# A change to a kernel

A Trainium2 kernel in raw Bass. Each change is traced through the code before it is run; then its result is given, and at the end why.

## The inputs

From the reference program:

~~~python
kernel_name = 'mk_adj_preln_d2_adj_r2_4a18cd'
_drawn_inputs = setup_inputs
def setup_inputs(seed: int=0):
    np.random.seed(seed)
    _w = jnp.asarray
    def _rec_inputs():
        import jax
        import jax.numpy as jnp
        _gk = jax.random.key(seed)
        x = -0.0005207 + 1.001 * jax.random.normal(jax.random.fold_in(_gk, 1), (2048, 256), jnp.float32)
        _w = (1.0 + jnp.arange(2048, dtype=jnp.float32)) ** (-0.5)
        _w = _w / _w.mean()
        _pij = jnp.clip(0.0078125 * _w[:, None] * _w[None, :], 0.0, 1.0)
        _a = jax.random.uniform(jax.random.fold_in(_gk, 2), (2048, 2048)) < _pij
        _af = _a.astype(jnp.float32)
        adj = _af
        return (x, adj)
    x, adj = _rec_inputs()
    def _L0_gnn_setup():
        import jax, jax.numpy as jnp
        import numpy as np
        N = 2048
        INPUT_DIM = 256
        KEY_DIM = 64
        OUT_DIM = 256
        N_HEADS = 8
        IDENTITY_BIAS = 0.01
        MASK_VAL = 1e+16
        def _xavier(key, shape, gain=np.sqrt(2.0)):
            std = gain * np.sqrt(2.0 / (shape[-2] + shape[-1]))
            return jax.random.normal(key, shape, dtype=jnp.float32) * np.float32(std)
        key = jax.random.key(seed)
        kx, ka, kk, kq, kv, ko = jax.random.split(key, 6)
        node_matrix = jax.random.normal(kx, (N, INPUT_DIM), dtype=jnp.float32)
        adjacency_matrix = jax.random.bernoulli(ka, 0.01, (N, N)).astype(jnp.float32)
        Wks = _xavier(kk, (N_HEADS, INPUT_DIM, KEY_DIM))
        Wqs = _xavier(kq, (N_HEADS, INPUT_DIM, KEY_DIM))
        Wvs = _xavier(kv, (N_HEADS, INPUT_DIM, KEY_DIM))
        Wo = _xavier(ko, (N_HEADS, KEY_DIM, OUT_DIM))
        return {'node_matrix': node_matrix, 'adjacency_matrix': adjacency_matrix, 'Wks': Wks, 'Wqs': Wqs, 'Wvs': Wvs, 'Wo': Wo}
    _L0_gnn_all = _L0_gnn_setup()
    _L0_gnn_in = {k: v for k, v in _L0_gnn_all.items() if k in ('Wks', 'Wqs', 'Wvs', 'Wo')}
    del _L0_gnn_all
    def _L1_gnn_setup():
        import jax, jax.numpy as jnp
        import numpy as np
        EPS = 1e-08
        key = jax.random.key(seed)
        k1, k2, k3, k4 = jax.random.split(key, 4)
        N, IN, OUT = (4096, 256, 256)
        x = jax.random.normal(k1, (N, IN), dtype=jnp.float32)
        adj = jax.random.uniform(k2, (N, N), dtype=jnp.float32)
        W = jax.random.normal(k3, (OUT, IN), dtype=jnp.float32) * (1.0 / np.sqrt(IN))
        b = jax.random.normal(k4, (OUT,), dtype=jnp.float32) * 0.01
        return {'x': x, 'adj': adj, 'W': W, 'b': b}
    _L1_gnn_all = _L1_gnn_setup()
    _L1_gnn_in = {k: v for k, v in _L1_gnn_all.items() if k in ('W', 'b')}
    del _L1_gnn_all
    return {'x': x, 'adj': adj, 'L0_gnn_Wks': _L0_gnn_in['Wks'], 'L0_gnn_Wqs': _L0_gnn_in['Wqs'], 'L0_gnn_Wvs': _L0_gnn_in['Wvs'], 'L0_gnn_Wo': _L0_gnn_in['Wo'], 'L1_gnn_W': _L1_gnn_in['W'], 'L1_gnn_b': _L1_gnn_in['b']}
def setup_inputs(seed=0):
    import zlib
    import numpy as np
    out = dict(_drawn_inputs(seed))
    spreads = {}
    factors = {'L1_gnn_b': 8.0}
    for name, (base, spread) in spreads.items():
        noise = np.random.default_rng([zlib.crc32(name.encode()), seed]).standard_normal(out[name].shape)
        drawn = base * np.exp(spread * noise) if base else spread * noise
        out[name] = jnp.asarray(drawn.astype(out[name].dtype))
    for name, factor in factors.items():
        out[name] = (out[name] * factor).astype(out[name].dtype)
    return out
~~~

## The kernel

This version passes the check below. Parts that the changes do not touch are left out, as marked.

~~~python
import concourse.bass as bass
from concourse import mybir
from contextlib import ExitStack
LAG = 3
LAG_BUFS = 4
LEAD = 3
PIECES = (1.3, 1.3, 0.65, 0.65)
AHEAD = (1.3, 7.8, 14.3, 20.8)
SPACING = 0.99
def place_jobs(jobs, steps):
    places, at = [], 0.0
    for _ in range(steps):
        for piece in PIECES:
            at += piece
            places.append(at)
    rest = (at - AHEAD[-1] - 3.0) / (len(jobs) - len(AHEAD)) * SPACING
    out, p = [[] for _ in places], 0
    for n, job in enumerate(jobs):
        want = AHEAD[n] if n < len(AHEAD) else AHEAD[-1] + 3.0 + (n - len(AHEAD)) * rest
        while places[p] < want - 1e-6:
            p += 1
        out[p].append(job)
    return out
def aux_jobs(blocks, tiles_per_block, halves):
    jobs = [("proj", 0), ("proj", 1), ("value", 0)]
    rows = []
    for a in range(blocks * tiles_per_block * halves):
        jobs.append(("max", a))
        if (a + 1) % (2 * tiles_per_block * halves) == 0:
            rows.append((a + 2, (a + 1) // (2 * tiles_per_block * halves) - 1))
        if rows and a == rows[0][0]:
            jobs.append(("crow", rows.pop(0)[1]))
    assert [b for _, b in rows] == [blocks // 2 - 1]
    return jobs
def adj_preln_kernel(nc, x, adj, Wks, Wqs, Wvs, Wo, W1, b1, out):
# ... lines 36 to 38 left out
    ALU = mybir.AluOpType
    ACT = mybir.ActivationFunctionType
    N, D = x.shape
    H, _, KD = Wqs.shape
    P = 128
    NT = N // P
    KT = D // P
    HK = H * KD
    CT = HK // P
    QB = 512
    NB = N // QB
    TB = QB // P
    MP = NT // 2
    ST = NB * MP
    HALF = 1024
    LN_EPS, DEG_EPS = 1e-5, 1e-8
    BIG = float(2 ** 53)
    MASK_STEP, DIAG_EPS = mask_constants()
    WS = 64.0
    VW = 2 * KD + 1
    JOBS = aux_jobs(NB, TB, N // HALF)
    NJ = len(JOBS) + 1
    POS = {job: i for i, job in enumerate(JOBS)}
    CROW_LAST = ("crow", NB // 2 - 1)
    PERIOD = JOBS[:LEAD] + [CROW_LAST] + JOBS[LEAD:]
    def job(h, kind, i):
        if (kind, i) == CROW_LAST:
            return (h + 1) * NJ + (LEAD - 1 if not (isinstance(h, int) and h == H - 1) else -1)
        n = POS[(kind, i)]
        if isinstance(h, int) and h == 0:
            return n
        return h * NJ + n - (n < LEAD)
    at_slot = place_jobs(PERIOD, ST)
    def pool_step(s):
        return s % 2 == 1
    def lo_count(h, s):
        mine = sum(pool_step(k) for k in range(s + 1))
        total = sum(pool_step(k) for k in range(ST))
        return h * (ST - total) + (s + 1 - mine), h * total + mine
    adj_rows = adj.rearrange("(t p) m -> t p m", p=P)
    x_rows = x.rearrange("(t p) d -> p t d", p=P)
    out_rows = out.rearrange("(t p) d -> p t d", p=P)
    mask_dram = nc.dram_tensor("mask_rows", (NT, P, N), bf16, kind="Internal").ap()
    ctx = ExitStack()
    with ctx:
        def sb(name, shape, dt):
            return ctx.enter_context(nc.sbuf_tensor(name, shape, dt))
        def pb(name, shape, dt):
            return ctx.enter_context(nc.psum_tensor(name, shape, dt))
        def sem(name):
            return ctx.enter_context(nc.semaphore(name))
        mask_T = sb("mask_T", [P, NT, N], bf16)
        mask_row = sb("mask_row", [P, 2, N], bf16)
        packs = sb("packs", [P, 2, 4, N], fp16)
# ... lines 93 to 98 left out
        work = sb("work", [P, 6 * 1024], fp32)
        heads_out = sb("heads_out", [P, NT, HK], fp32)
        junk = sb("junk", [P, HALF], bf16)
        id32 = sb("id32", [P, P], fp32)
        id16 = sb("id16", [P, P], fp16)
        idb = sb("idb", [P, P], bf16)
        mask_id = sb("mask_id", [P, P], fp16)
        diag_floor = sb("diag_floor", [P, P], bf16)
# ... lines 107 to 109 left out
        o_sum = sb("o_sum", [P, TB, KD], fp32)
# ... lines 111 to 118 left out
        deg = sb("deg", [P, NT], fp32)
        deg_root = sb("deg_root", [P, NT], fp32)
        dis = sb("dis", [P, NT], fp32)
        adj_diag = sb("adj_diag", [P, NT], fp32)
        def kA(p): return packs[:, p, 0, :]
        def kB(p): return packs[:, p, 1, :]
        def qA(p): return packs[:, p, 2, :]
        def qB(p): return packs[:, p, 3, :]
        def prob(s): return work[:, 1024 * (s % 2):1024 * (s % 2) + 1024]
        def prob_hi(s): return work[:, 2048 + 512 * (s % LAG_BUFS):2560 + 512 * (s % LAG_BUFS)].bitcast(fp16)
        def prob_lo(s): return work[:, 4096 + 512 * (s % LAG_BUFS):4608 + 512 * (s % LAG_BUFS)].bitcast(fp16)
        x_in = work[:, 0:NT * D].rearrange("p (t d) -> p t d", d=D)
        early = mask_T[:, :, :].rearrange("p t q -> p (t q)").bitcast(fp32)
        h_in = early[:, 0:NT * D].rearrange("p (t d) -> p t d", d=D)
        o = NT * D
        wqk_in = early[:, o:o + KT * HK * 2].rearrange("p (t h c) -> p t h c", t=KT, h=H)
        o += KT * HK * 2
        wv_in = early[:, o:o + KT * HK].rearrange("p (t c) -> p t c", t=KT)
        NA = 3
        rows_in = heads_out[:, :, :].rearrange("p t c -> p (t c)")[:, 0:NA * N]\
            .rearrange("p (b m) -> p b m", b=NA)
        deg_junk = heads_out[:, :, :].rearrange("p t c -> p (t c)")[:, NA * N:NA * N + N // 2].bitcast(bf16)
        late = wqk[:, :, :, :, :].rearrange("p a t h c -> p (a t h c)").bitcast(fp32)
        wo = late[:, 0:CT * D].rearrange("p (c d) -> p c d", d=D)
        w1_in = late[:, CT * D:(CT + KT) * D].rearrange("p (t d) -> p t d", d=D)
        bias = late[:, (CT + KT) * D:(CT + KT + 1) * D]
        w1T = wv[:, :, :, :].rearrange("p a t c -> p (a t c)").bitcast(fp32)[:, 0:KT * D]\
            .rearrange("p (t d) -> p t d", d=D)
        x2 = packs[:, 0, :, :].rearrange("p a n -> p (a n)").bitcast(fp32)\
            .rearrange("p (t d) -> p t d", d=D)
        g_split = hT[:, :, :, :].rearrange("p a b n -> p (a b n)")\
            .rearrange("p (t a d) -> p t a d", a=2, d=D)
        def ot_sb(t): return work[:, 2048 + 512 * (t % 2):2560 + 512 * (t % 2)]
        def g_f(g): return work[:, 1024 * (g % 2):1024 * (g % 2) + 1024]
        def agg_sb(b): return work[:, 1024 * (b % 2):1024 * (b % 2) + 1024]
        scores_ps = [pb(f"scores_ps{i}", [P, 2, QB], fp32) for i in range(2)]
        aux_ps = pb("aux_ps", [P, 2, QB], fp32)
        acc_ps = pb("acc_ps", [P, 2, QB], fp32)
        acc = acc_ps[:, :, :].rearrange("p b (j c) -> p (b j) c", c=QB // 2)
        aux_flat = aux_ps[:, :, :].rearrange("p b c -> p (b c)")
        def sc_flat(i): return scores_ps[i % 2][:, :, :].rearrange("p b c -> p (b c)")
        def sc_bf(i): return sc_flat(i).bitcast(bf16)
        x_loaded = sem("x_loaded")
        w_loaded = sem("w_loaded")
        late_loaded = sem("late_loaded")
        rows_loaded = [sem(f"rows_loaded{i}") for i in range(NA)]
        mask_loaded = [sem(f"mask_loaded{i}") for i in range(2)]
        mask_stored = [sem(f"mask_stored{i}") for i in range(2)]
        x_again = sem("x_again")
        out_stored = sem("out_stored")
        consts = sem("consts")
        order_dve = sem("order_dve")
        order_pool = sem("order_pool")
        order_act = sem("order_act")
        var_ready = sem("var_ready")
# ... lines 174 to 176 left out
        tr_done = sem("tr_done")
        tr_hi = sem("tr_hi")
        tr_used = sem("tr_used")
        w_split = sem("w_split")
        w1_tr = sem("w1_tr")
        w1_used = sem("w1_used")
        deg_done = sem("deg_done")
        mask_built = sem("mask_built")
        maskT_filled = sem("maskT_filled")
        maskT_used = sem("maskT_used")
        aux_ready = sem("aux_ready")
        aux_done = sem("aux_done")
        packs_ready = sem("packs_ready")
        c_ready = sem("c_ready")
        proj_begun = sem("proj_begun")
        max_begun = sem("max_begun")
        scores_ready = sem("scores_ready")
        exp_done = sem("exp_done")
        hi_done = sem("hi_done")
        lo_dve = sem("lo_dve")
        lo_pool = sem("lo_pool")
# ... lines 198 to 211 left out
        y_done = sem("y_done")
        y_ready = sem("y_ready")
        block = ctx.enter_context(nc.Block())
        NC = 5
        @block.sync
        def _(sp):
            sp.dma_start(x_in, x_rows).then_inc(x_loaded, 16)
            for t in range(KT):
                for src, c in ((Wqs, 0), (Wks, KD)):
                    sp.dma_start(wqk_in[:, t, :, c:c + KD],
                                 src[:, t * P:(t + 1) * P, :].rearrange("h p k -> p h k")).then_inc(w_loaded, 16)
                sp.dma_start(wv_in[:, t, :].rearrange("p (h k) -> p h k", h=H),
                             Wvs[:, t * P:(t + 1) * P, :].rearrange("h p k -> p h k")).then_inc(w_loaded, 16)
            def store_mask(t):
                sp.wait_ge(mask_built, t + 1)
                sp.dma_start(mask_dram[t], mask_row[:, t % 2, :]).then_inc(mask_stored[t % 2], 16)
            for t in range(NT):
                if t >= NA:
                    sp.wait_ge(deg_done, t - NA + 1)
                    sp.wait_ge(mask_built, t - NA + 1)
                sp.dma_start(rows_in[:, t % NA, :], adj_rows[t]).then_inc(rows_loaded[t % NA], 16)
                if t >= 2:
                    store_mask(t - 2)
            store_mask(NT - 2)
            store_mask(NT - 1)
            for i in range(2):
                sp.wait_ge(mask_stored[i], 16 * (NT // 2))
            sp.wait_ge(maskT_filled, NT)
            def mask_rows(h):
                for t in range(NT):
                    last = job(h, "max", 2 * t - 3) if t >= 2 else job(h - 1, "max", 2 * (NT + t) - 3)
                    sp.wait_ge(aux_done, last + 1)
                    sp.dma_start(mask_row[:, t % 2, :], mask_dram[t]).then_inc(mask_loaded[t % 2], 16)
            mask_rows(1)
            with sp.Fori(0, (H - 2) // 2) as i:
                mask_rows(2 * i + 2)
                mask_rows(2 * i + 3)
            sp.wait_ge(scores_ready, (H - 1) * ST)
            sp.dma_start(x2, x_rows).then_inc(x_again, 16)
            sp.wait_ge(aux_done, job(H - 1, "max", 0) + 1)
            sp.dma_start(wo, Wo.rearrange("h k d -> (h k) d").rearrange("(c p) d -> p c d", p=P))\
                .then_inc(late_loaded, 16)
            sp.dma_start(w1_in, W1.rearrange("(t p) d -> p t d", p=P)).then_inc(late_loaded, 16)
            sp.dma_start(bias, b1.rearrange("(a d) -> a d", a=1).to_broadcast([P, D])).then_inc(late_loaded, 16)
            for t in range(NT):
                sp.wait_ge(y_ready, t + 1)
                sp.dma_start(out_rows[:, t, :], x2[:, t, :]).then_inc(out_stored, 16)
            sp.wait_ge(out_stored, 16 * NT)
        @block.gpsimd
        def _(pool):
            g = nc.gpsimd
            g.memset(id32[:, :], 0.0).then_inc(order_pool, 1)
            g.memset(diag_floor[:, :], -BIG).then_inc(order_pool, 1)
            pool.wait_ge(order_pool, 2)
            g.affine_select(out=id32[:, :], in_=id32[:, :], compare_op=ALU.not_equal, fill=1.0,
                            base=0, pattern=[[-1, P]], channel_multiplier=1).then_inc(consts, 1)
            g.affine_select(out=diag_floor[:, :], in_=diag_floor[:, :], compare_op=ALU.not_equal,
                            fill=DIAG_EPS, base=0, pattern=[[-1, P]], channel_multiplier=1).then_inc(consts, 1)
            pool.wait_ge(consts, 2)
            g.tensor_copy(id16[:, :], id32[:, :]).then_inc(consts, 1)
            g.tensor_copy(idb[:, :], id32[:, :]).then_inc(consts, 1)
            g.tensor_scalar(mask_id[:, :], id32[:, :], MASK_STEP, None, ALU.mult).then_inc(consts, 1)
            def low_parts(h):
                for s in range(ST):
                    if pool_step(s):
                        pool.wait_ge(hi_done, h * ST + s + 1)
                        g.tensor_tensor(prob_lo(s), prob(s), prob_hi(s), ALU.subtract).then_inc(lo_pool, 1)
            low_parts(0)
            with pool.Fori(0, (H - 2) // 2) as i:
                low_parts(2 * i + 1)
                low_parts(2 * i + 2)
            low_parts(H - 1)
            pool.wait_ge(late_loaded, 48)
            for b in range(NB):
                pool.wait_ge(g_norm, b + 1)
                rows = x2[:, b * TB:(b + 1) * TB, :]
                g.tensor_tensor(rows, rows, bias.rearrange("p (o d) -> p o d", o=1).to_broadcast([P, TB, D]),
                                ALU.add).then_inc(x2b_ready, 1)
        @block.scalar
        def _(act):
            a = nc.scalar
            act.wait_ge(var_ready, 1)
            a.activation(root[:, :], ve[:, :], ACT.Sqrt).then_inc(root_ready, 1)
            act.wait_ge(rstd_ready, 1)
            for t in range(NT):
                last = a.activation(h_in[:, t, :], x_in[:, t, :], ACT.Relu,
                                    bias=shift[:, t:t + 1], scale=rstd[:, t:t + 1])
                if t % 8 == 7:
                    last.then_inc(norm_done, 1)
            for g in range(2 * KT):
                half, t = g // KT, g % KT
                act.wait_ge(tr_done, g + 1)
                a.activation(hT[:, 0, t, half * HALF:(half + 1) * HALF], sc_flat(g), ACT.Copy).then_inc(tr_hi, 1)
            for t in range(NT):
                act.wait_ge(rows_loaded[t % NA], 16 * (t // NA + 1))
                if t >= 1:
                    act.wait_ge(deg_done, t)
                a.activation(deg_junk, rows_in[:, t % NA, :], ACT.Copy, accum_out=deg[:, t:t + 1]).then_inc(deg_done, 1)
                act.wait_ge(maskT_filled, t + 1)
                a.activation(mask_T[:, :, t * P:(t + 1) * P], sc_bf(t).rearrange("p (m q) -> p m q", q=P),
                             ACT.Copy).then_inc(maskT_used, 1)
            def probabilities(h, first):
                for s in range(ST):
                    n = h * ST + s
                    act.wait_ge(scores_ready, n + 1)
                    if not first or s >= 2:
                        ps = s - 2 if s >= 2 else s - 2 + ST
                        dve_n, pool_n = lo_count(h if s >= 2 else h - 1, ps)
                        if pool_step(ps):
                            act.wait_ge(lo_pool, pool_n)
                        else:
                            act.wait_ge(lo_dve, dve_n)
                    a.activation(prob(s), sc_flat(s), ACT.Exp).then_inc(exp_done, 1)
                    if not first or s >= LAG_BUFS:
                        act.wait_ge(pv_done, n - LAG_BUFS + 1)
                    act.wait_ge(exp_done, n + 1)
                    a.activation(prob_hi(s), prob(s), ACT.Copy).then_inc(hi_done, 1)
            probabilities(0, True)
            with act.Fori(0, (H - 2) // 2) as i:
                probabilities(2 * i + 1, False)
                probabilities(2 * i + 2, False)
            probabilities(H - 1, False)
            act.wait_ge(var_ready, 2)
            a.activation(deg_root[:, :], dis[:, :], ACT.Sqrt).then_inc(root_ready, 1)
            act.wait_ge(pv_done, H * ST)
            act.wait_ge(w1_tr, 1)
            a.activation(w1T.rearrange("p a b -> p (a b)"), scores_ps[0][:, 1, :], ACT.Copy).then_inc(w1_used, 1)
            for t in range(NT):
                act.wait_ge(ot_filled, t + 1)
                if t >= 2:
                    act.wait_ge(wo_done, t - 1)
                a.activation(ot_sb(t), scores_ps[t % 2][:, 0, :], ACT.Copy).then_inc(ot_ready, 1)
                if t % TB == TB - 1:
                    b = t // TB
                    act.wait_ge(var_ready, 3 + b)
                    a.activation(root[:, b * TB:t + 1], ve[:, b * TB:t + 1], ACT.Sqrt).then_inc(root_ready, 1)
                if t % TB == 2 and t > TB or t == NT - 1:
                    for b in ([t // TB - 1] if t < NT - 1 else [NB - 1]):
                        act.wait_ge(rstd_ready, 2 + b)
                        if b >= 2:
                            act.wait_ge(g_ready, b - 1)
                        for u in range(TB):
                            k = b * TB + u
                            last = a.activation(g_f(b)[:, u * D:(u + 1) * D], x2[:, k, :], ACT.Relu,
                                                bias=shift[:, k:k + 1], scale=rstd[:, k:k + 1])
                        last.then_inc(g_norm, 1)
                        act.wait_ge(g_norm, b + 1)
                        a.activation(g_split[:, b * TB:(b + 1) * TB, 0, :],
                                     g_f(b).rearrange("p (t d) -> p t d", d=D), ACT.Copy).then_inc(g_hi, 1)
            for b in range(NB):
                act.wait_ge(agg_done, b + 1)
                if b < 2:
                    act.wait_ge(g_ready, NB)
                else:
                    act.wait_ge(y_done, TB * (b - 1))
                a.activation(agg_sb(b), sc_flat(b), ACT.Copy).then_inc(agg_ready, 1)
        @block.vector
        def _(dve):
            v = nc.vector
            chain = {"base": 0, "n": 0}
            def link(ins):
                chain["n"] += 1
                return ins.then_inc(order_dve, 1)
            def settle():
                dve.wait_ge(order_dve, chain["base"] + chain["n"])
            def newton_rsqrt(y, r, value, w):
                link(v.reciprocal(y, r))
                settle()
                link(v.tensor_tensor(w, y, y, ALU.mult))
                settle()
                link(v.tensor_tensor(w, w, value, ALU.mult))
                settle()
                link(v.tensor_scalar(w, w, -0.5, 1.5, ALU.mult, ALU.add))
                settle()
                link(v.tensor_tensor(y, y, w, ALU.mult))
                settle()
            for p in range(2):
                link(v.memset(packs[64:65, p, 1, :], -1.0))
                link(v.memset(values[:, p, :, 2 * KD:VW], 1.0))
            dve.wait_ge(x_loaded, 16)
            for t in range(NT):
                link(v.bn_stats(stats[:, t, :], x_in[:, t, :]))
            settle()
            for t in range(NT):
                link(v.bn_aggr(mv[:, t, :], stats[:, t, :]))
            settle()
            v.tensor_scalar(ve[:, :], mv[:, :, 1], LN_EPS, None, ALU.add).then_inc(var_ready, 1)
            dve.wait_ge(root_ready, 1)
            newton_rsqrt(rstd[:, :], root[:, :], ve[:, :], newton[:, :])
            v.scalar_tensor_tensor(out=shift[:, :], in0=mv[:, :, 0], scalar=-1.0, in1=rstd[:, :],
                                   op0=ALU.mult, op1=ALU.mult).then_inc(rstd_ready, 1)
            dve.wait_ge(w_loaded, 16 * 3 * KT)
            for src, dst, q in ((wqk_in[:, :, :, 0:KD], wqk[:, :, :, :, 0:KD], True),
                                (wqk_in[:, :, :, KD:2 * KD], wqk[:, :, :, :, KD:2 * KD], False),
# ... lines 406 to 419 left out
            def drain(h, kind, i, par, in_loop, masks_here=False):
                n = job(h, kind, i)
                if kind == "proj":
                    dve.wait_ge(aux_ready, n + 1)
                    link(v.tensor_scalar(split_hi[:, :], aux_flat, 1.0 / WS, None, ALU.mult))
                    settle()
                    ins = v.scalar_tensor_tensor(out=split_lo[:, :], in0=aux_flat, scalar=1.0 / WS,
                                                 in1=split_hi[:, :], op0=ALU.mult, op1=ALU.subtract)
                    ins.then_inc(aux_done, 1)
                    cols = slice(i * HALF, (i + 1) * HALF)
                    dve.wait_ge(aux_done, n + 1)
                    if in_loop and i == 0 and not (isinstance(h, int) and h == 1):
                        dve.wait_ge(scores_ready, (h - 1) * ST)
                    v.tensor_copy(kA(par)[0:64, cols], split_hi[64:128, :])
                    v.tensor_copy(kA(par)[64:128, cols], split_hi[64:128, :])
                    v.tensor_copy(qA(par)[0:64, cols], split_hi[0:64, :])
                    v.tensor_copy(qA(par)[64:128, cols], split_lo[0:64, :])
                    v.tensor_copy(qB(par)[0:64, cols], split_hi[0:64, :])
                    v.tensor_copy(kB(par)[0:64, cols], split_lo[64:128, :]).then_inc(packs_ready, 1)
                    dve.wait_ge(packs_ready, 2 * h + i + 1)
                elif kind == "value":
                    vals = values[:, par, :, :]
                    src = aux_flat.rearrange("p (m k) -> p m k", k=KD)
                    if in_loop and not (isinstance(h, int) and h == 1):
                        dve.wait_ge(pv_done, (h - 1) * ST)
                    dve.wait_ge(aux_ready, n + 1)
                    link(v.tensor_scalar(vals[:, :, KD:2 * KD], src, 1.0 / WS, None, ALU.mult))
                    settle()
                    v.scalar_tensor_tensor(out=vals[:, :, 0:KD], in0=src, scalar=1.0 / WS,
                                           in1=vals[:, :, KD:2 * KD], op0=ALU.mult, op1=ALU.subtract)\
                        .then_inc(aux_done, 1)
                elif kind == "max":
                    t, half = i // 2, i % 2
                    if not masks_here and half == 0:
                        dve.wait_ge(mask_loaded[t % 2], 16 * ((h - 1) * (NT // 2) + t // 2 + 1))
                    dve.wait_ge(aux_ready, n + 1)
                    if in_loop:
                        dve.sem_inc(max_begun, 1)
                    v.tensor_tensor_reduce(out=junk[:, :], in0=aux_flat,
                                           in1=mask_row[:, t % 2, half * HALF:(half + 1) * HALF],
                                           scale=1.0, scalar=-3e38, op0=ALU.add, op1=ALU.max,
                                           accum_out=cmax[:, par, t, half:half + 1]).then_inc(aux_done, 1)
                    if i % (4 * TB) == 4 * TB - 1:
                        tiles = slice(i // (4 * TB) * 2 * TB, (i // (4 * TB) + 1) * 2 * TB)
                        dve.wait_ge(aux_done, n + 1)
                        v.tensor_tensor(c16[:, par, tiles], cmax[:, par, tiles, 0], cmax[:, par, tiles, 1],
                                        ALU.max).then_inc(c_ready, 1)
                else:
                    dve.wait_ge(aux_ready, n + 1)
                    v.tensor_copy(qB(par)[64:65, i * HALF:(i + 1) * HALF], aux_flat[0:1, :]).then_inc(aux_done, 1)
            for kind, i in JOBS[0:3]:
                drain(0, kind, i, 0, False)
            dve.wait_ge(consts, NC)
            def build_mask(t):
                diag = slice(t * P, (t + 1) * P)
                dve.wait_ge(rows_loaded[t % NA], 16 * (t // NA + 1))
                link(v.tensor_tensor_reduce(out=o_sum[:, 0:P // KD, :].rearrange("p t k -> p (t k)"), in0=rows_in[:, t % NA, diag], in1=id32[:, :],
                                            scale=1.0, scalar=0.0, op0=ALU.mult, op1=ALU.add,
                                            accum_out=adj_diag[:, t:t + 1]))
                if t >= 2:
                    dve.wait_ge(mask_stored[t % 2], 16 * (t // 2))
                    dve.wait_ge(maskT_filled, t - 1)
                    dve.wait_ge(aux_done, job(0, "max", 2 * t - 3) + 1)
                link(v.tensor_scalar(mask_row[:, t % 2, :], rows_in[:, t % NA, :], -1.0, BIG, ALU.add, ALU.mult))
                settle()
                v.tensor_tensor(mask_row[:, t % 2, diag], mask_row[:, t % 2, diag], diag_floor[:, :],
                                ALU.max).then_inc(mask_built, 1)
            queue = list(JOBS[3:])
            for t in range(NT + 1):
                if t < NT:
                    build_mask(t)
                while t >= 1 and queue and (queue[0][0] == "crow" or queue[0][1] < 2 * t):
                    kind, i = queue.pop(0)
                    if kind == "max" and i % 2 == 0:
                        dve.wait_ge(mask_built, i // 2 + 1)
                    drain(0, kind, i, 0, False, masks_here=True)
            def evacuate(h, b):
                settle()
                link(v.reciprocal(o_rec[:, :], acc[:, :, 2 * KD]))
                link(v.tensor_copy(o_lo[:, :, :], acc[:, :, 0:KD]))
                settle()
                v.tensor_tensor(o_sum[:, :, :], acc[:, :, KD:2 * KD], o_lo[:, :, :], ALU.add).then_inc(acc_used, 1)
                dve.wait_ge(acc_used, NB * h + b + 1)
                link(v.tensor_tensor(heads_out[:, b * TB:(b + 1) * TB, bass.ds(h * KD, KD)], o_sum[:, :, :],
                                     o_rec[:, :].rearrange("p (t o) -> p t o", o=1).to_broadcast([P, TB, KD]),
                                     ALU.mult))
            LINKS = 3 * NB + 3
# ... lines 507 to 510 left out
                def low(hh, st):
                    if not pool_step(st):
                        dve.wait_ge(hi_done, hh * ST + st + 1)
                        v.tensor_tensor(prob_lo(st), prob(st), prob_hi(st), ALU.subtract).then_inc(lo_dve, 1)
                def drains(slot):
                    for kind, i in at_slot[slot]:
                        if (kind, i) == CROW_LAST:
                            drain(h, kind, i, par, True)
                        elif not last:
                            drain(h + 1, kind, i, 1 - par, True)
# ... lines 521 to 538 left out
            with dve.Fori(0, (H - 2) // 2) as i:
                period(2 * i + 1, 1, False, False)
                period(2 * i + 2, 0, False, False)
            period(H - 1, 1, False, True)
            dve.wait_ge(pv_done, H * ST)
            evacuate(H - 1, NB - 1)
            settle()
            dve.sem_inc(heads_done, 1)
            link(v.tensor_scalar(adj_diag[:, :], adj_diag[:, :], -1.0, None, ALU.add))
            link(v.tensor_scalar(dis[:, :], deg[:, :], DEG_EPS, None, ALU.add))
            settle()
            dve.sem_inc(var_ready, 1)
            for t in range(NT):
                link(v.tensor_scalar(mask_T[:, t, :], mask_T[:, t, :], 1.0 / BIG, 1.0, ALU.mult, ALU.add))
            settle()
            for t in range(NT):
                blk = mask_T[:, t, t * P:(t + 1) * P]
                v.scalar_tensor_tensor(out=blk, in0=idb[:, :], scalar=adj_diag[:, t:t + 1], in1=blk,
                                       op0=ALU.mult, op1=ALU.add).then_inc(adjT_ready, 1)
            dve.wait_ge(root_ready, 2)
            link(v.tensor_copy(ve[:, :], dis[:, :]))
# ... lines 560 to 595 left out
            for t in range(NT):
                dve.wait_ge(y_done, t + 1)
                v.scalar_tensor_tensor(out=x2[:, t, :], in0=acc_ps[:, t % 2, 0:D], scalar=dis[:, t:t + 1],
                                       in1=x2[:, t, :], op0=ALU.mult, op1=ALU.add).then_inc(y_ready, 1)
        @block.tensor
        def _(pe):
            m = nc.tensor
            pe.wait_ge(consts, NC)
            for g in range(2 * KT):
                half, t = g // KT, g % KT
                if t == 0:
                    pe.wait_ge(norm_done, half + 1)
                if g >= 2:
                    pe.wait_ge(tr_used, g - 1)
# ... lines 610 to 613 left out
            pe.wait_ge(w_split, 1)
            pe.wait_ge(tr_used, 2 * KT)
            TERMS = ((0, 0), (1, 0), (0, 1))
            def fill(h, kind, i, par, in_loop):
                n = job(h, kind, i)
                if kind == "max" and i == 0:
                    pe.wait_ge(packs_ready, 2 * h + 2)
                if kind == "crow":
                    pe.wait_ge(c_ready, NB // 2 * h + i + 1)
                if in_loop or n >= 1:
                    pe.wait_ge(aux_done, n)
                if kind == "proj":
                    if in_loop:
                        pe.sem_inc(proj_begun, 1)
                    for c in range(2):
                        cols = slice(i * HALF + c * QB, i * HALF + (c + 1) * QB)
                        steps = [(t, wp, hp) for t in range(KT) for wp, hp in TERMS]
                        for k, (t, wp, hp) in enumerate(steps):
                            weights = wqk[:, wp, t, :, :].rearrange("p h c -> p (h c)")
                            last = m.matmul(aux_ps[:, c, :], weights[:, bass.ds(h * 2 * KD, 2 * KD)],
                                            hT[:, hp, t, cols], start=(k == 0), stop=(k == len(steps) - 1))
                elif kind == "value":
                    for u in range(NT):
                        steps = [(t, wp, hp) for t in range(KT) for wp, hp in TERMS]
                        for k, (t, wp, hp) in enumerate(steps):
                            last = m.matmul(aux_flat[:, u * KD:(u + 1) * KD], hT[:, hp, t, u * P:(u + 1) * P],
                                            wv[:, wp, t, bass.ds(h * KD, KD)],
                                            start=(k == 0), stop=(k == len(steps) - 1))
                elif kind == "max":
                    t, half = i // 2, i % 2
                    for c in range(2):
                        k0 = half * HALF + c * QB
                        last = m.matmul(aux_ps[:, c, :], qA(par)[:, t * P:(t + 1) * P], kA(par)[:, k0:k0 + QB],
                                        start=True, stop=True)
                else:
                    for u in range(2 * TB):
                        t = i * 2 * TB + u
                        last = m.matmul(aux_flat[0:1, u * P:(u + 1) * P], c16[:, par, t:t + 1],
                                        id16[:, :], start=True, stop=True)
                last.then_inc(aux_ready, 1)
            for kind, i in JOBS[0:3]:
                fill(0, kind, i, 0, False)
            queue = list(JOBS[3:])
            for t in range(NT + 1):
                if t < NT:
                    pe.wait_ge(mask_built, t + 1)
                    if t >= 2:
                        pe.wait_ge(maskT_used, t - 1)
                    for u in range(NT):
                        last = m.transpose(sc_bf(t)[:, u * P:(u + 1) * P], mask_row[:, t % 2, u * P:(u + 1) * P],
                                           idb[:, :])
                    last.then_inc(maskT_filled, 1)
                while t >= 1 and queue and (queue[0][0] == "crow" or queue[0][1] < 2 * t):
                    fill(0, *queue.pop(0), 0, False)
            pe.wait_ge(maskT_used, NT)
            def scores(h, s, par, first, a):
                b, pair = s // MP, s % MP
                if s % (2 * MP) == 0 and a == 0:
                    pe.wait_ge(aux_done, job(h, "crow", b // 2) + 1)
                if a == 0 and (not first or s >= 2):
                    pe.wait_ge(exp_done, h * ST + s - 1)
                q = slice(b * QB, (b + 1) * QB)
                t = 2 * pair + a
                k = slice(t * P, (t + 1) * P)
                dst = scores_ps[s % 2][:, a, :]
                m.matmul(dst, kA(par)[:, k], qA(par)[:, q], start=True, stop=False)
                m.matmul(dst, kB(par)[0:65, k], qB(par)[0:65, q], start=False, stop=False)
                last = m.matmul(dst, mask_id[:, :], mask_T[:, t, q], start=False, stop=True)
                if a == 1:
                    last.then_inc(scores_ready, 1)
# ... lines 684 to 702 left out
                def fills(slot):
                    for kind, i in at_slot[slot]:
                        if (kind, i) == CROW_LAST:
                            fill(h, kind, i, par, True)
                        elif not last:
                            fill(h + 1, kind, i, 1 - par, True)
# ... lines 709 to 754 left out
            def aggregate(b):
                if b >= 2:
                    pe.wait_ge(agg_ready, b - 1)
                for c in range(KT):
                    for t in range(NT):
                        for part in range(2):
                            last = m.matmul(scores_ps[b % 2][:, c, :], g_split[:, t, part, c * P:(c + 1) * P],
                                            mask_T[:, t, b * QB:(b + 1) * QB],
                                            start=(t == 0 and part == 0), stop=(t == NT - 1 and part == 1))
                last.then_inc(agg_done, 1)
            def transform(b):
                pe.wait_ge(agg_ready, b + 1)
                for u in range(TB):
                    t = b * TB + u
                    if t >= 2:
                        pe.wait_ge(y_ready, t - 1)
                    for c in range(KT):
                        last = m.matmul(acc_ps[:, t % 2, 0:D],
                                        agg_sb(b)[:, c * QB + u * P:c * QB + (u + 1) * P],
                                        w1T[:, c, :], start=(c == 0), stop=(c == KT - 1))
                    last.then_inc(y_done, 1)
# ... lines 776 to 794 left out
_INS = ['x', 'adj', 'L0_gnn_Wks', 'L0_gnn_Wqs', 'L0_gnn_Wvs', 'L0_gnn_Wo', 'L1_gnn_W', 'L1_gnn_b']
_OUTS = [((2048, 256), 'float32')]
def kernel(**inputs):
# ... lines 798 to 803 left out
    for name in _INS:
        a = _np.ascontiguousarray(inputs[name])
        arrays[f"in_{name}_dram"] = a
        args.append(nc.dram_tensor(f"in_{name}_dram", a.shape, _mybir.dt.from_np(a.dtype), kind="ExternalInput").ap())
    for i, (shape, dtype) in enumerate(_OUTS):
        dt = _mybir.dt.from_np(_np.dtype(dtype))
        args.append(nc.dram_tensor(f"out_{i}_dram", shape, dt, kind="ExternalOutput").ap())
# ... lines 811 to 815 left out
~~~

## The check

Each version is built for the chip and then run in the instruction-level simulator with its race detector on. The run must end, and the outputs must be finite and agree with the reference within bounds. A version can fail by a data race, a semaphore race, a deadlock, NaN or inf, wrong values, a read of memory that it has not written, or a refusal by the build. The simulator fills memory that was never written with NaN and refuses most reads of bytes that still belong to an earlier tile.

## Change 1, to the kernel above

~~~diff
--- before.py
+++ after.py
@@ -128,16 +128,14 @@
         def prob_hi(s): return work[:, 2048 + 512 * (s % LAG_BUFS):2560 + 512 * (s % LAG_BUFS)].bitcast(fp16)
         def prob_lo(s): return work[:, 4096 + 512 * (s % LAG_BUFS):4608 + 512 * (s % LAG_BUFS)].bitcast(fp16)
         x_in = work[:, 0:NT * D].rearrange("p (t d) -> p t d", d=D)
-        early = mask_T[:, :, :].rearrange("p t q -> p (t q)").bitcast(fp32)
-        h_in = early[:, 0:NT * D].rearrange("p (t d) -> p t d", d=D)
-        o = NT * D
-        wqk_in = early[:, o:o + KT * HK * 2].rearrange("p (t h c) -> p t h c", t=KT, h=H)
-        o += KT * HK * 2
-        wv_in = early[:, o:o + KT * HK].rearrange("p (t c) -> p t c", t=KT)
+        h_in = x_in
+        wqk_in = work[:, NT * D:NT * D + KT * HK * 2].rearrange("p (t h c) -> p t h c", t=KT, h=H)
         NA = 3
-        rows_in = heads_out[:, :, :].rearrange("p t c -> p (t c)")[:, 0:NA * N]\
-            .rearrange("p (b m) -> p b m", b=NA)
-        deg_junk = heads_out[:, :, :].rearrange("p t c -> p (t c)")[:, NA * N:NA * N + N // 2].bitcast(bf16)
+        heads_flat = heads_out[:, :, :].rearrange("p t c -> p (t c)")
+        rows_in = heads_flat[:, 0:NA * N].rearrange("p (b m) -> p b m", b=NA)
+        wv_in = heads_flat[:, NA * N:NA * N + KT * HK].rearrange("p (t c) -> p t c", t=KT)
+        NM = 4
+        mask_ring = packs[:, 1, :, :].bitcast(bf16)
         late = wqk[:, :, :, :, :].rearrange("p a t h c -> p (a t h c)").bitcast(fp32)
         wo = late[:, 0:CT * D].rearrange("p (c d) -> p c d", d=D)
         w1_in = late[:, CT * D:(CT + KT) * D].rearrange("p (t d) -> p t d", d=D)
@@ -158,12 +156,12 @@
         aux_flat = aux_ps[:, :, :].rearrange("p b c -> p (b c)")
         def sc_flat(i): return scores_ps[i % 2][:, :, :].rearrange("p b c -> p (b c)")
         def sc_bf(i): return sc_flat(i).bitcast(bf16)
-        x_loaded = sem("x_loaded")
         w_loaded = sem("w_loaded")
         late_loaded = sem("late_loaded")
+        x_parts = [sem(f"x_parts{i}") for i in range(4)]
         rows_loaded = [sem(f"rows_loaded{i}") for i in range(NA)]
         mask_loaded = [sem(f"mask_loaded{i}") for i in range(2)]
-        mask_stored = [sem(f"mask_stored{i}") for i in range(2)]
+        mask_stored = [sem(f"mask_stored{i}") for i in range(NM)]
         x_again = sem("x_again")
         out_stored = sem("out_stored")
         consts = sem("consts")
@@ -180,10 +178,11 @@
         w_split = sem("w_split")
         w1_tr = sem("w1_tr")
         w1_used = sem("w1_used")
-        deg_done = sem("deg_done")
+        mask_raw = sem("mask_raw")
         mask_built = sem("mask_built")
         maskT_filled = sem("maskT_filled")
-        maskT_used = sem("maskT_used")
+        maskT_act = sem("maskT_act")
+        maskT_dve = sem("maskT_dve")
         aux_ready = sem("aux_ready")
         aux_done = sem("aux_done")
         packs_ready = sem("packs_ready")
@@ -215,7 +214,9 @@
         NC = 5
         @block.sync
         def _(sp):
-            sp.dma_start(x_in, x_rows).then_inc(x_loaded, 16)
+            for i in range(4):
+                part = slice(i * NT // 4, (i + 1) * NT // 4)
+                sp.dma_start(x_in[:, part, :], x_rows[:, part, :]).then_inc(x_parts[i], 16)
             for t in range(KT):
                 for src, c in ((Wqs, 0), (Wks, KD)):
                     sp.dma_start(wqk_in[:, t, :, c:c + KD],
@@ -224,23 +225,23 @@
                              Wvs[:, t * P:(t + 1) * P, :].rearrange("h p k -> p h k")).then_inc(w_loaded, 16)
             def store_mask(t):
                 sp.wait_ge(mask_built, t + 1)
-                sp.dma_start(mask_dram[t], mask_row[:, t % 2, :]).then_inc(mask_stored[t % 2], 16)
+                sp.dma_start(mask_dram[t], mask_ring[:, t % NM, :]).then_inc(mask_stored[t % NM], 16)
             for t in range(NT):
                 if t >= NA:
-                    sp.wait_ge(deg_done, t - NA + 1)
-                    sp.wait_ge(mask_built, t - NA + 1)
+                    sp.wait_ge(mask_raw, t - NA + 1)
                 sp.dma_start(rows_in[:, t % NA, :], adj_rows[t]).then_inc(rows_loaded[t % NA], 16)
-                if t >= 2:
-                    store_mask(t - 2)
-            store_mask(NT - 2)
-            store_mask(NT - 1)
-            for i in range(2):
-                sp.wait_ge(mask_stored[i], 16 * (NT // 2))
-            sp.wait_ge(maskT_filled, NT)
+                if t >= NA:
+                    store_mask(t - NA)
+            for t in range(NT - NA, NT):
+                store_mask(t)
+            for i in range(NM):
+                sp.wait_ge(mask_stored[i], 16 * (NT // NM))
             def mask_rows(h):
                 for t in range(NT):
-                    last = job(h, "max", 2 * t - 3) if t >= 2 else job(h - 1, "max", 2 * (NT + t) - 3)
-                    sp.wait_ge(aux_done, last + 1)
+                    if t >= 2:
+                        sp.wait_ge(aux_done, job(h, "max", 2 * t - 3) + 1)
+                    elif not (isinstance(h, int) and h == 1):
+                        sp.wait_ge(aux_done, job(h - 1, "max", 2 * (NT + t) - 3) + 1)
                     sp.dma_start(mask_row[:, t % 2, :], mask_dram[t]).then_inc(mask_loaded[t % 2], 16)
             mask_rows(1)
             with sp.Fori(0, (H - 2) // 2) as i:
@@ -276,6 +277,12 @@
                     if pool_step(s):
                         pool.wait_ge(hi_done, h * ST + s + 1)
                         g.tensor_tensor(prob_lo(s), prob(s), prob_hi(s), ALU.subtract).then_inc(lo_pool, 1)
+            for i in range(NM):
+                pool.wait_ge(mask_stored[i], 16 * (NT // NM))
+            pool.wait_ge(maskT_filled, NT)
+            pool.wait_ge(aux_done, job(0, "max", 2 * NT - 1) + 1)
+            g.memset(packs[64:65, 1, 1, :], -1.0).then_inc(order_pool, 1)
+            pool.wait_ge(order_pool, 3)
             low_parts(0)
             with pool.Fori(0, (H - 2) // 2) as i:
                 low_parts(2 * i + 1)
@@ -293,23 +300,32 @@
             act.wait_ge(var_ready, 1)
             a.activation(root[:, :], ve[:, :], ACT.Sqrt).then_inc(root_ready, 1)
             act.wait_ge(rstd_ready, 1)
+            def raw_mask(t):
+                act.wait_ge(rows_loaded[t % NA], 16 * (t // NA + 1))
+                if t >= NM:
+                    act.wait_ge(mask_stored[t % NM], 16 * (t // NM))
+                    act.wait_ge(maskT_filled, t - NM + 1)
+                    act.wait_ge(aux_done, job(0, "max", 2 * (t - NM) + 1) + 1)
+                a.activation(mask_ring[:, t % NM, :], rows_in[:, t % NA, :], ACT.Copy, scale=BIG, bias=-BIG,
+                             accum_out=deg[:, t:t + 1]).then_inc(mask_raw, 1)
+            def keep_mask_T(t):
+                act.wait_ge(maskT_filled, t + 1)
+                a.activation(mask_T[:, 0:MP, t * P:(t + 1) * P],
+                             sc_bf(t)[:, 0:HALF].rearrange("p (m q) -> p m q", q=P), ACT.Copy).then_inc(maskT_act, 1)
             for t in range(NT):
                 last = a.activation(h_in[:, t, :], x_in[:, t, :], ACT.Relu,
                                     bias=shift[:, t:t + 1], scale=rstd[:, t:t + 1])
                 if t % 8 == 7:
                     last.then_inc(norm_done, 1)
+                    raw_mask(t // 8)
             for g in range(2 * KT):
                 half, t = g // KT, g % KT
                 act.wait_ge(tr_done, g + 1)
                 a.activation(hT[:, 0, t, half * HALF:(half + 1) * HALF], sc_flat(g), ACT.Copy).then_inc(tr_hi, 1)
-            for t in range(NT):
-                act.wait_ge(rows_loaded[t % NA], 16 * (t // NA + 1))
-                if t >= 1:
-                    act.wait_ge(deg_done, t)
-                a.activation(deg_junk, rows_in[:, t % NA, :], ACT.Copy, accum_out=deg[:, t:t + 1]).then_inc(deg_done, 1)
-                act.wait_ge(maskT_filled, t + 1)
-                a.activation(mask_T[:, :, t * P:(t + 1) * P], sc_bf(t).rearrange("p (m q) -> p m q", q=P),
-                             ACT.Copy).then_inc(maskT_used, 1)
+            for t in range(2, NT + 2):
+                if t < NT:
+                    raw_mask(t)
+                keep_mask_T(t - 2)
             def probabilities(h, first):
                 for s in range(ST):
                     n = h * ST + s
@@ -385,11 +401,12 @@
                 settle()
                 link(v.tensor_tensor(y, y, w, ALU.mult))
                 settle()
+            link(v.memset(packs[64:65, 0, 1, :], -1.0))
             for p in range(2):
-                link(v.memset(packs[64:65, p, 1, :], -1.0))
                 link(v.memset(values[:, p, :, 2 * KD:VW], 1.0))
-            dve.wait_ge(x_loaded, 16)
-            for t in range(NT):
+            for t in range(NT):
+                if t % (NT // 4) == 0:
+                    dve.wait_ge(x_parts[t // (NT // 4)], 16)
                 link(v.bn_stats(stats[:, t, :], x_in[:, t, :]))
             settle()
             for t in range(NT):
@@ -455,8 +472,9 @@
                     dve.wait_ge(aux_ready, n + 1)
                     if in_loop:
                         dve.sem_inc(max_begun, 1)
+                    rows = mask_ring[:, t % NM, :] if masks_here else mask_row[:, t % 2, :]
                     v.tensor_tensor_reduce(out=junk[:, :], in0=aux_flat,
-                                           in1=mask_row[:, t % 2, half * HALF:(half + 1) * HALF],
+                                           in1=rows[:, half * HALF:(half + 1) * HALF],
                                            scale=1.0, scalar=-3e38, op0=ALU.add, op1=ALU.max,
                                            accum_out=cmax[:, par, t, half:half + 1]).then_inc(aux_done, 1)
                     if i % (4 * TB) == 4 * TB - 1:
@@ -467,32 +485,36 @@
                 else:
                     dve.wait_ge(aux_ready, n + 1)
                     v.tensor_copy(qB(par)[64:65, i * HALF:(i + 1) * HALF], aux_flat[0:1, :]).then_inc(aux_done, 1)
-            for kind, i in JOBS[0:3]:
+            dve.wait_ge(consts, NC)
+            def finish_mask(t):
+                blk = mask_ring[:, t % NM, t * P:(t + 1) * P]
+                dve.wait_ge(mask_raw, t + 1)
+                if t >= 1:
+                    dve.wait_ge(mask_built, t)
+                link(v.tensor_tensor_reduce(out=o_sum[:, 0:P // KD, :].rearrange("p t k -> p (t k)"), in0=blk,
+                                            in1=id32[:, :], scale=1.0, scalar=0.0, op0=ALU.mult, op1=ALU.add,
+                                            accum_out=adj_diag[:, t:t + 1]))
+                settle()
+                v.tensor_tensor(blk, blk, diag_floor[:, :], ALU.max).then_inc(mask_built, 1)
+            def keep_mask_T(t):
+                dve.wait_ge(maskT_filled, t + 1)
+                v.tensor_copy(mask_T[:, MP:NT, t * P:(t + 1) * P],
+                              sc_bf(t)[:, HALF:2 * HALF].rearrange("p (m q) -> p m q", q=P)).then_inc(maskT_dve, 1)
+            for t, (kind, i) in enumerate(JOBS[0:3]):
+                finish_mask(t)
+                if t >= 1:
+                    keep_mask_T(t - 1)
                 drain(0, kind, i, 0, False)
-            dve.wait_ge(consts, NC)
-            def build_mask(t):
-                diag = slice(t * P, (t + 1) * P)
-                dve.wait_ge(rows_loaded[t % NA], 16 * (t // NA + 1))
-                link(v.tensor_tensor_reduce(out=o_sum[:, 0:P // KD, :].rearrange("p t k -> p (t k)"), in0=rows_in[:, t % NA, diag], in1=id32[:, :],
-                                            scale=1.0, scalar=0.0, op0=ALU.mult, op1=ALU.add,
-                                            accum_out=adj_diag[:, t:t + 1]))
-                if t >= 2:
-                    dve.wait_ge(mask_stored[t % 2], 16 * (t // 2))
-                    dve.wait_ge(maskT_filled, t - 1)
-                    dve.wait_ge(aux_done, job(0, "max", 2 * t - 3) + 1)
-                link(v.tensor_scalar(mask_row[:, t % 2, :], rows_in[:, t % NA, :], -1.0, BIG, ALU.add, ALU.mult))
-                settle()
-                v.tensor_tensor(mask_row[:, t % 2, diag], mask_row[:, t % 2, diag], diag_floor[:, :],
-                                ALU.max).then_inc(mask_built, 1)
             queue = list(JOBS[3:])
-            for t in range(NT + 1):
+            for t in range(3, NT + 3):
                 if t < NT:
-                    build_mask(t)
-                while t >= 1 and queue and (queue[0][0] == "crow" or queue[0][1] < 2 * t):
-                    kind, i = queue.pop(0)
-                    if kind == "max" and i % 2 == 0:
-                        dve.wait_ge(mask_built, i // 2 + 1)
-                    drain(0, kind, i, 0, False, masks_here=True)
+                    finish_mask(t)
+                if t <= NT:
+                    keep_mask_T(t - 1)
+                while queue and (queue[0][0] == "crow" or queue[0][1] < 2 * (t - 2)):
+                    drain(0, *queue.pop(0), 0, False, masks_here=True)
+            for i in range(NM):
+                dve.wait_ge(mask_stored[i], 16 * (NT // NM))
             def evacuate(h, b):
                 settle()
                 link(v.reciprocal(o_rec[:, :], acc[:, :, 2 * KD]))
@@ -544,7 +566,9 @@
             evacuate(H - 1, NB - 1)
             settle()
             dve.sem_inc(heads_done, 1)
-            link(v.tensor_scalar(adj_diag[:, :], adj_diag[:, :], -1.0, None, ALU.add))
+            link(v.tensor_scalar(adj_diag[:, :], adj_diag[:, :], 1.0 / BIG, None, ALU.mult))
+            link(v.tensor_scalar(deg[:, :], deg[:, :], 1.0 / BIG, float(N), ALU.mult, ALU.add))
+            settle()
             link(v.tensor_scalar(dis[:, :], deg[:, :], DEG_EPS, None, ALU.add))
             settle()
             dve.sem_inc(var_ready, 1)
@@ -651,21 +675,26 @@
                         last = m.matmul(aux_flat[0:1, u * P:(u + 1) * P], c16[:, par, t:t + 1],
                                         id16[:, :], start=True, stop=True)
                 last.then_inc(aux_ready, 1)
-            for kind, i in JOBS[0:3]:
+            def transpose_mask(t):
+                pe.wait_ge(mask_built, t + 1)
+                if t >= 2:
+                    pe.wait_ge(maskT_act, t - 1)
+                    pe.wait_ge(maskT_dve, t - 1)
+                for u in range(NT):
+                    last = m.transpose(sc_bf(t)[:, u * P:(u + 1) * P], mask_ring[:, t % NM, u * P:(u + 1) * P],
+                                       idb[:, :])
+                last.then_inc(maskT_filled, 1)
+            for t, (kind, i) in enumerate(JOBS[0:3]):
+                transpose_mask(t)
                 fill(0, kind, i, 0, False)
             queue = list(JOBS[3:])
-            for t in range(NT + 1):
+            for t in range(3, NT + 3):
                 if t < NT:
-                    pe.wait_ge(mask_built, t + 1)
-                    if t >= 2:
-                        pe.wait_ge(maskT_used, t - 1)
-                    for u in range(NT):
-                        last = m.transpose(sc_bf(t)[:, u * P:(u + 1) * P], mask_row[:, t % 2, u * P:(u + 1) * P],
-                                           idb[:, :])
-                    last.then_inc(maskT_filled, 1)
-                while t >= 1 and queue and (queue[0][0] == "crow" or queue[0][1] < 2 * t):
+                    transpose_mask(t)
+                while queue and (queue[0][0] == "crow" or queue[0][1] < 2 * (t - 2)):
                     fill(0, *queue.pop(0), 0, False)
-            pe.wait_ge(maskT_used, NT)
+            pe.wait_ge(maskT_act, NT)
+            pe.wait_ge(maskT_dve, NT)
             def scores(h, s, par, first, a):
                 b, pair = s // MP, s % MP
                 if s % (2 * MP) == 0 and a == 0:
~~~

### Trace

1. Inventory, in diff order.
- Aliases: `h_in = x_in`; `wqk_in` moves into `work`, `wv_in` into `heads_out`; `deg_junk` goes; `mask_ring` is `packs[:, 1]` as bf16, `NM = 4`.
- Semaphores: `x_parts` (4), `mask_stored` (4), `mask_raw`, `maskT_act`, `maskT_dve`; `x_loaded`, `deg_done`, `maskT_used` go.
- SP: x in four parts, stores from the ring, looser waits at h=1.
- Pool: memset of kB(1) row 64 after four kinds of wait.
- ACT: `raw_mask` builds the mask and degree sum; `keep_mask_T` copies half of the transpose.
- DVE: `finish_mask`, the other half, a lagged queue, rescaled `adj_diag` and `deg`.
- PE: `transpose_mask` starts beside the first three fills.

2. Do the new views fit? `work` has 6144 fp32. `x_in` takes 16*256 = 4096 and `wqk_in` 2*512*2 = 2048, ending at 6144. `heads_out` has 16*512 = 8192; `rows_in` takes 6144 and `wv_in` 1024, ending at 7168. `packs[:, 1]` is four rows of 2048 two-byte elements, so the ring has four full slots. All are disjoint and in bounds.

3. Is the in-place Relu safe? DVE reads each x part after `x_parts[...] >= 16`, settles, then signals `rstd_ready`; ACT overwrites after that. PE waits `norm_done`, incremented at t=7 and t=15. `wqk_in` is overwritten by `prob_lo` only after `hi_done`, behind scores and so behind PE's `w_split`. The split lines are partly left out, but PE's wait is printed.

4. Mask values: Copy with scale 2^53 and bias -2^53 gives 0 for a=1 and -2^53 for a=0, exact in bf16. ScalarE takes scale and bias immediates, and its accumulator adds the fp32 results. The sum is -(N-deg)*2^53 with at most 2048 units, exact in fp32. The tail computes `deg/BIG + 2048`, the true degree. `adj_diag` is read from the raw diagonal before the floor, since `settle()` stands between, and scaled by 1/BIG gives a-1, the former value. A settle precedes `dis`.

5. First trips. SP issues rows 0, 1, 2. ACT runs raw(0) after Relu 7 and raw(1) after Relu 15, with no ring wait for t<4. DVE finishes mask 0, raising `mask_built` to 1. PE transposes 0, fills proj 0, and DVE drains it. DVE finishes 1, keeps 0, drains proj 1. ACT's loop at t=2 runs raw(2), then keep(0). PE's transpose 2 needs `maskT_act >= 1` and `maskT_dve >= 1`; both come from keep(0). At t=3, row 3 needs only `mask_raw >= 1`. Both engines then process max 0 and max 1, so `aux_done` becomes 5.

6. Ring reuse at t=4: raw(4) needs `mask_stored[0] >= 16`, `maskT_filled >= 1` and `aux_done >= job(0,"max",1)+1 = 5`. SP issued store 0 at its t=3, PE transposed 0, and DVE drained max 1 at its t=3. In general raw(t) needs max 2t-7, while DVE trip t-1 drains all i < 2t-6. No cycle follows. Every reader of the slot, DMA, PE and DVE, is covered.

7. Middle and end. After max 17 comes crow 0; both queues pop it at trip 11 under the same rule. At t=14 DVE drains 22 and 23, allowing raw(15), which needs max 23. Transpose 15 needs both keeps at 14: ACT keep(13) follows raw(15) and DVE keep(13) came at trip 14. ACT ends with keep(15) at t=17, DVE at t=16. SP stores 12 in trip 15 and then 13, 14 and 15, four per slot, hence 64.

8. The removed `dve.wait_ge(mask_built, i // 2 + 1)`: could DVE read its own diagonal write too early? The Trainium skill warns that DRAIN does not make same-engine read-after-write safe. Trip t drains tile t-3, while `finish_mask(t)` waited for `mask_built >= t`. Without a finish, at t=18 tile 15 needs 16 builds; keep(15) waited for `maskT_filled >= 16`, which PE reaches only after `mask_built >= 16`. Ordered.

9. PSUM sharing: `sc_bf(t)[:, 0:HALF]` is 1024 bf16, 2 KiB, exactly bank 0; DVE reads bank 1. The PSUM page forbids two engines in one bank and quadrant, and they use different banks. Transpose t reuses the pair only after both keep(t-2) counts. The first transpose follows `tr_used, 2 * KT`; the PSUM readers behind it are partly left out, though `tr_hi` and `tr_used` gate that phase. PE starts scores after both counts reach 16.

10. Could head 1's packs hit the ring early? DVE passes all four `mask_stored >= 64`, its own drains, and `maskT_filled >= 16` before period 0. ACT's last raw write precedes `mask_built` 16. Its pack writes are therefore ordered after every ring access.

11. Pool's `-1.0`: it waits for stores, transposes and `aux_done >= 36`. JOBS holds 3+32+1 = 36, all drained before the periods, so the wait is satisfiable. DVE writes kB(1) only on partitions 0-63, disjoint from row 64. Does PE see the row at head 1? Pool waits `order_pool >= 3` before its first `lo_pool`; ACT's Exp at s=3 waits for that, and PE's scores at s=5 of head 0 wait for that `exp_done`. Head 1 scores come later. The omitted period lines are not needed for this chain.

12. Reloads: `mask_rows(1)` writes `mask_row` slots 0 and 1 with no aux wait; the prologue no longer touches that buffer. The DRAM rows are complete by the four store waits. Later t waits on max 2t-3, and loop h is an expression, so the wait remains there.

13. Semaphore counts: row t+3 is issued after raw(t), which waited for row t's load, and store t+4 after raw(t+4), which waited for store t. No two DMAs in flight share those counters. `o_sum` scratch reuse is held by the `mask_built >= t` wait; the `values` memsets are unchanged.

14. The forecast is a pass. The riskiest new access is Pool's late write of kB(1) row 64 over the mask ring; it is closed before by `pool.wait_ge(aux_done, job(0, "max", 2 * NT - 1) + 1)` with the store and transpose waits, and after by `pool.wait_ge(order_pool, 3)` ahead of `lo_pool`. Residual doubt lies in the omitted period and split lines.

Verdict before the run: it passes the check (chance of passing: 86 in 100).

### Result

The version passed the check.

## Why change 1 passed

A near version failed with a data race:

~~~text
RaceCondition: Serialization hazard (Pool instruction with Q7 core 0 writing SBUF partitions 64-79 then Pool instruction with Q7 core 4 writing SBUF partitions 64-79): the earlier instruction is Pool instruction #13 and engine Pool is only synchronized with Pool instructions through #12 when the current instruction issues; two Q7 cores both reading, or both writing, the same 16 SBUF partitions at the same time can corrupt data and hang the Pool engine (seen on trn2 hardware). Make the Pool engine wait for the earlier instruction's completion before it issues the current one.
Earlier instruction:
[cut]
~~~

From that version to this one:

~~~diff
--- before.py
+++ after.py
@@ -283,4 +283,5 @@
             pool.wait_ge(aux_done, job(0, "max", 2 * NT - 1) + 1)
             g.memset(packs[64:65, 1, 1, :], -1.0).then_inc(order_pool, 1)
+            pool.wait_ge(order_pool, 3)
             low_parts(0)
             with pool.Fori(0, (H - 2) // 2) as i:
~~~

The easiest place to break was Pool's new `g.memset(packs[64:65, 1, 1, :], -1.0)`. Pool's Q7 cores are counted from an operand's start partition, so core 0 does this memset and works on the group 64-79. The first `g.tensor_tensor(prob_lo(s), prob(s), prob_hi(s), ALU.subtract)` spans all 128 partitions from 0, so core 4 serves 64-79 there.

The rule comes from the message and the GPSIMD page. Two cores must not write the same 16 partitions at once, and consecutive Pool instructions are no barrier between cores. That the bytes differ (`packs` against `work`) does not help. `hi_done` does not help either: ACT increments it, and it says nothing about the memset's completion.

`pool.wait_ge(order_pool, 3)` closes this. Two opening memsets and this one make exactly 3, so the wait needs the memset itself to complete. The near version lacks only that line, and the message reports core 0 then core 4 on 64-79, synchronized only through #12 while the earlier instruction is #13. The pair is likely this memset and the first subtract, since the instruction text is cut.

The ring bytes under the memset are safe through the `mask_stored`, `maskT_filled` and `aux_done` waits before it.

The trace in hindsight. The forecast was right, but its reason for the deciding line was incomplete. Step 11 used `order_pool >= 3` only to show that PE sees row 64 by head 1. It never asked which Q7 cores serve partitions 64-79 in the memset and in the next subtract, and that is what the near run shows the line preventing.

Step 1 is false in "after four kinds of wait": there are three kinds before the memset, `mask_stored`, `maskT_filled` and `aux_done`, six waits in all. The other recounts hold, among them 36 jobs, `aux_done` 5 and 64 per store semaphore.

Steps 3 and 14 left doubt on left-out split and period lines; the simulator run settles it for the checker, not for the chip.

To carry over. When a Pool instruction that starts at a nonzero partition is added beside one that starts at 0, map both to Q7 cores from their start partitions, and check for a Pool wait on the first one's completion where different cores meet on the same 16 partitions, even if the bytes differ.
